# A change to a kernel

A Trainium2 kernel in raw Bass. Each change is traced through the code before it is run; then its result is given, and at the end why.

## The inputs

From the reference program:

~~~python
kernel_name = 'mk_prb_d1_jaxref_r8_148c53'
~~~

The reference program's inputs, by name, type and shape:

~~~text
L0_attn_x: float32 [8, 256, 256]
L0_attn_w_qkv: float32 [768, 256]
L0_attn_b_qkv: float32 [768]
L0_attn_w_o: float32 [256, 256]
L0_attn_b_o: float32 [256]
L0_ffn_gate_w: float32 [64, 256]
L0_ffn_w_gate_up: float32 [64, 352, 256]
L0_ffn_w_down: float32 [64, 256, 176]
L0_ffn_ws_gate_up: float32 [704, 256]
L0_ffn_ws_down: float32 [256, 352]
~~~

## The kernel

This version passes the check below. Parts that the changes do not touch are left out, as marked.

~~~python
import concourse.bass as bass
from concourse import mybir
def block_kernel(nc, x, gate, wqkv, bqk, bvo, wo, wsgu, wsd, wgu, wd, out):
    f32, f32r, bf16, i32, u32 = (mybir.dt.float32, mybir.dt.float32r, mybir.dt.bfloat16,
                                 mybir.dt.int32, mybir.dt.uint32)
    ALU = mybir.AluOpType
    ACT = mybir.ActivationFunctionType
    AX = mybir.AxisListType
    P = 128
    TOK, D = x.shape
    TILES = TOK // P
    B = 8
    SEQ = TOK // B
    H, HD = 16, 16
    DC = D // P
    E = gate.shape[2]
    K = 6
    F = 176
    FH = F // 2
    FS = 2 * F
    SC = FS // FH
    SCALE = float(HD) ** -0.5
    LN_EPS, TOPK_EPS = 1e-5, 1e-20
    SLOTS = 2 * P
    REG = E * SLOTS
    OVT = (TOK * K) // P
    ROW = 272
    C_IDX, C_W, C_TOK = D, D + K, D + 2 * K
    GN, GO = 2 * F, DC * 2 * F
# ... lines 30 to 35 stand in the diff
    place = [(nc.sbuf_base + 63) // 64 * 64]
    def sb(name, shape, dt, at=None):
        n = 2 if dt == bf16 else 4
        for s in shape[1:]:
            n *= s
        where = place[0] if at is None else at[0]
        t = nc.alloc_sbuf_tensor_at(name, shape, dt, offset=where, align_bytes=32)
        if at is None:
            place[0] += (n + 31) // 32 * 32
            assert place[0] <= nc.sbuf_usable_end, (name, place[0])
        else:
            at[0] += (n + 31) // 32 * 32
            assert at[0] <= at[1], (name, at)
        return t
# ... lines 50 to 54 left out
    def within(r, skip=0):
        return [r[0] + skip, r[0] + r[1]]
    ident = sb("ident", [P, P], f32)
    before = sb("before", [P, P], bf16)
    ones = sb("ones", [P, P], bf16)
    iota_e = sb("iota_e", [P, E], f32)
# ... lines 61 to 66 left out
    posi = sb("posi", [P, TILES * K], i32)
    nov_i = sb("nov_i", [P, 2], i32)
# ... lines 69 to 74 left out
    masksum = sb("masksum", [P, E], bf16)
    ovc = sb("ovc", [P, 2, E], f32)
    base = sb("base", [P, TILES, D], f32)
    r_xe = region(TILES * ROW * 4)
    XE = sb("XE", [P, TILES, ROW], f32, within(r_xe))
    r_xt = region(2 * DC * TOK * 4)
    a = within(r_xt)
    XH = sb("XH", [P, DC, TOK], f32r, a)
    XL = sb("XL", [P, DC, TOK], f32r, a)
    r_raw = region(4 * WN * 4)
    raw = sb("raw", [P, 4 * WN], f32, within(r_raw))
    O_GATE, O_QKV = 0, DC * E
    O_WO = O_QKV + DC * 3 * D
    O_SGU = O_WO + DC * D
    O_SD = O_SGU + DC * 2 * FS
    NST = O_SD + SC * D
    WSH = sb("WSH", [P, NST], f32r)
    WSL = sb("WSL", [P, NST], f32r)
    a = within(r_raw)
# ... lines 94 to 107 stand in the diff
    aSTH = sb("aSTH", [FH, 2, SC * P], f32r, a)
    aSTL = sb("aSTL", [FH, 2, SC * P], f32r, a)
    V = sb("V", [P, 2, 2, H, 32], f32)
    stg = [sb(n, [P, 2, SEQ], f32r) for n in ("qhi", "qlo", "khi", "klo")]
    r_at = region(16384)
    a = within(r_at)
    EX = sb("EX", [P, 3, 2 * SEQ], f32, a)
    OTs = sb("OTs", [P, 2, SEQ], f32, a)
# ... lines 116 to 119 left out
    oh = sb("oh", [P, TILES * K, E], bf16, a)
    fill = sb("fill", [P, 2, ROW], f32, a)
# ... lines 122 to 140 left out
    ov_aT = sb("ov_aT", [FH, 2, P], f32, a)
    ov_y = sb("ov_y", [P, D], f32, a)
    ov_c = sb("ov_c", [P, 4], f32, a)
    ov_id = sb("ov_id", [P, 2], i32, a)
    ov_cmp = sb("ov_cmp", [P, OVT, E], f32, within(r_xt))
    ov_e = sb("ov_e", [P, OVT], f32, within(r_xe))
# ... lines 147 to 152 stand in the diff
    ones2_ok = sem("ones2_ok")
    wq_in, w_in0, b_in = sem("wqkv_in"), sem("weights_in"), sem("bias_in")
    const_ok = sem("const_ok")
    var_ok, sqrt_ok, xn_ok = sem("var_ok"), sem("sqrt_ok"), sem("xn_ok")
# ... lines 157 to 163 stand in the diff
    route_ok, fill_in, fill_free = sem("route_ok"), sem("fill_in"), sem("fill_free")
    xbo_ok = sem("x_plus_bo_ok")
    sgu_full, ssilu_ok, sact_ok = sem("shared_gu_full"), sem("shared_silu_ok"), sem("shared_act_ok")
    sat_hi, sat_ok = sem("shared_actT_hi"), sem("shared_actT_ok")
    stg_q, stg_k, qk_w = sem("q_staged"), sem("k_staged"), sem("qk_written")
    qk_in = [sem(f"qk_in{s}") for s in range(3)]
    m_in = [sem(f"m_in{s}") for s in range(3)]
    s_full, max_ok, st_full, exp_ok = sem("s_full"), sem("max_ok"), sem("st_full"), sem("prob_ok")
    pv_ok, ot_ok, norm_ok = sem("pv_ok"), sem("ot_ok"), sem("norm_ok")
    v_ok, m_ok, m_w = sem("v_ok"), sem("m_ok"), sem("m_written")
    ont_ok, base_ok, out_w = sem("onT_ok"), sem("base_ok"), sem("out_written")
    scat_in = sem("rows_scattered")
    w_in = [sem(f"w_in{s}") for s in range(4)]
    r_in = [sem(f"rows_in{s}") for s in range(4)]
    guH_ok, gu_split, wd_split = sem("guH_ok"), sem("gu_split"), sem("wd_split")
    xt_full, xtH_ok, xt_ok = sem("xt_full"), sem("xtH_ok"), sem("xt_ok")
    gu_full, silu_ok, mul_ok = sem("gu_full"), sem("silu_ok"), sem("mul_ok")
    at_full, atH_ok, at_ok = sem("at_full"), sem("atH_ok"), sem("at_ok")
    dn_full, y_ok, scat, y_free = sem("dn_full"), sem("y_ok"), sem("added"), sem("y_free")
    wcol_ok, w_step, dh_ok = sem("wcol_ok"), sem("wcol_step"), sem("down_hi_ok")
    ov_e_ok, ov_in, ov_xT_full, ov_xT_ok = sem("ov_e_ok"), sem("ov_in"), sem("ov_xT_full"), sem("ov_xT_ok")
    ov_gu, ov_silu, ov_mul, ov_at = sem("ov_gu"), sem("ov_silu"), sem("ov_mul"), sem("ov_at")
# ... lines 186 to 211 left out
    uses += [("sY", TILES - 1), ("mT", 0), ("q", 2), ("k", 2)]
# ... lines 213 to 215 left out
    def bank_of(u):
        return PB[A_B[USE[u] % 2]]
    def static(w, off, c, width, lo, n):
        s = off + c * width + lo
# ... lines 220 to 226 stand in the diff
    assert SPARE == SLOTS
    def load_w(sp, c, i, e):
        if e is None:
            sp.wait_ge(gu_split, 4 * i + (c - 3))
            sp.wait_ge(wd_split, 4 * i + (c - 3))
        elif e == 0:
            sp.wait_ge(route_ok, 1)
        o = c * WN
# ... lines 235 to 238 left out
        sp.dma_start(raw[:, o:o + GO], sg_.rearrange("a p n -> (a p) n")).then_inc(w_in[c], 16)
        sp.dma_start(raw[0:FH, o + GO:o + WN], sd_.rearrange("a p n -> (a p) n")).then_inc(w_in[c], 16)
    def load_rows(sp, c, i, e):
        if e is None:
            sp.wait_ge(xt_full, 4 * i + (c - 3))
            sp.wait_ge(wcol_ok, 4 * i + (c - 3))
            src = xs_d[bass.ds((4 * i + c) * SLOTS, SLOTS), :]
        else:
            if e == 0:
# ... lines 248 to 253 stand in the diff
    def _(sp):
        sp.dma_start(base[:, 0:4, :], x_v[:, 0:4, :]).then_inc(x_in[0], 16)
        sp.dma_start(raw[:, O_GATE:O_QKV].rearrange("p (c n) -> p c n", c=DC), gate).then_inc(wq_in, 16)
        sp.dma_start(raw[:, O_QKV:O_WO].rearrange("p (c n) -> p c n", c=DC), wqkv).then_inc(wq_in, 16)
        for g in range(1, 4):
            sp.dma_start(base[:, 4 * g:4 * g + 4, :], x_v[:, 4 * g:4 * g + 4, :]).then_inc(x_in[g], 16)
        sp.dma_start(bq[:, :], bqk).then_inc(b_in, 16)
        sp.dma_start(bv[:, :], bvo[0:1, :].broadcast_to([P, D])).then_inc(b_in, 16)
        sp.dma_start(bo[:, :], bvo[1:2, :].broadcast_to([P, D])).then_inc(b_in, 16)
        sp.dma_start(raw[:, O_WO:O_SGU].rearrange("p (c n) -> p c n", c=DC), wo).then_inc(w_in0, 16)
        sp.dma_start(raw[:, O_SGU:O_SD].rearrange("p (c n) -> p c n", c=DC), wsgu).then_inc(w_in0, 16)
        sp.dma_start(raw[0:FH, O_SD:NST].rearrange("p (c n) -> p c n", c=SC), wsd).then_inc(w_in0, 16)
# ... lines 266 to 268 left out
        def fill_part(i):
            for e in range(per * i, per * i + per):
                sp.dma_start(xs_v[:, e, :, :], fill[:, :, :]).then_inc(fill_in, 16)
# ... lines 272 to 335 left out
        with sp.If(over > 0):
            sp.wait_ge(ov_e_ok, 1)
            with sp.Fori(0, OVT, 1) as j:
                with sp.If(over > j):
# ... lines 340 to 345 left out
                    sp.dma_start(ov_x[:, :], xs_d[bass.ds(j * P + REG, P), :]).then_inc(ov_in, 16)
# ... lines 347 to 349 left out
    def _(pool):
        n = [0]
        def link(ins):
# ... lines 353 to 364 stand in the diff
        link(pool.iota(iota_e[:, :], pattern=[[1, E]], base=0, channel_multiplier=0,
                       allow_small_or_imprecise_dtypes=True))
        link(pool.iota(ecur[:, :], pattern=[[1, 4]], base=-4, channel_multiplier=0,
                       allow_small_or_imprecise_dtypes=True))
        link(pool.memset(XE[:, :, C_TOK + 1:ROW], 0.0))
        link(pool.iota(XE[:, :, C_TOK:C_TOK + 1].bitcast(i32), pattern=[[P, TILES], [0, 1]], base=0,
                       channel_multiplier=1))
        link(pool.memset(V[:, :, :, :, HD:32], 0.0))
        link(pool.memset(V[:, :, :, :, HD:HD + 1], 1.0))
        for s in range(2):
# ... lines 375 to 384 stand in the diff
            xo_v = xs_d[REG:REG + OVT * P, :].rearrange("(j p) c -> p j c", p=P)
            with pool.Fori(0, OVT, 1) as j:
                pool.dma_start(xo_v[:, bass.ds(j, 1), :], fill[:, 0:1, :]).then_inc(ov_add, 16)
            pool.wait_ge(ov_add, 16 * OVT)
        pool.sem_inc(fill_free, 1)
        pool.wait_ge(fill_in, 16 * E)
        for t in range(TILES):
            for k in range(K):
                i = t * K + k
                pool.indirect_dma_start(xs_d, bass.IndirectOffsetOnAxis(ap=posi[:, i:i + 1], axis=0),
                                        XE[:, t, :], None).then_inc(scat_in, 16)
        pool.sem_inc(y_free, 1)
        def add(i, c, first=False, second=False):
# ... lines 398 to 400 left out
            else:
                pool.wait_ge(scat, 128 * i + 32 * c)
                pool.sem_inc(y_free, 1)
            for j in range(2):
                pool.indirect_dma_start(out, bass.IndirectOffsetOnAxis(ap=ids[:, c, j:j + 1], axis=0),
                                        y[:, c, j, :], None, compute_op=ALU.add).then_inc(scat, 16)
# ... lines 407 to 427 left out
    def _(pe):
        def product(dst, lh, ll, rh, rl, first=True, last=True):
            pe.matmul(dst, lhsT=lh, rhs=rh, start=first, stop=False)
            pe.matmul(dst, lhsT=lh, rhs=rl, start=False, stop=False)
            return pe.matmul(dst, lhsT=ll, rhs=rh, start=False, stop=last)
# ... lines 433 to 436 left out
        def xt_tiles(i):
            pe.wait_ge(xn_ok, 2 * i + 2)
            bk = claim(("xt", i))
            for c in range(DC):
                for j in range(2):
                    last = pe.transpose(bk[:, (2 * c + j) * P:(2 * c + j + 1) * P],
                                        in_=XE[:, 2 * i + j, c * P:(c + 1) * P], identity=ident[:, :])
            last.then_inc(a_full, 1)
        def project(which, b):
            u = (which, b)
            bk = claim(u)
            col = 0 if which == "q" else D
            for k in range(2):
                for c in range(DC):
                    last = product(bk[:, k * SEQ:(k + 1) * SEQ],
                                   static(WSH, O_QKV, c, 3 * D, col + k * P, P),
                                   static(WSL, O_QKV, c, 3 * D, col + k * P, P),
                                   XH[:, c, b * SEQ:(b + 1) * SEQ], XL[:, c, b * SEQ:(b + 1) * SEQ],
                                   c == 0, c == DC - 1)
            last.then_inc(a_full, 1)
        def values(b):
            bk = claim(("v", b))
            for j in range(2):
                for c in range(DC):
                    t = slice((2 * b + j) * P, (2 * b + j + 1) * P)
                    last = product(bk[:, j * D:(j + 1) * D], XH[:, c, t], XL[:, c, t],
                                   static(WSH, O_QKV, c, 3 * D, 2 * D, D),
                                   static(WSL, O_QKV, c, 3 * D, 2 * D, D), c == 0, c == DC - 1)
            last.then_inc(a_full, 1)
        def scores(n):
            b, h = divmod(n, H)
            k, lo = h // 2, 64 * (h % 2)
# ... lines 469 to 475 stand in the diff
                last = pe.matmul(PB[S_B[n % 2]][:, j * SEQ:(j + 1) * SEQ],
                                 lhsT=QS[b % 3][lo:lo + 3 * HD, k, j * P:(j + 1) * P],
                                 rhs=KS[b % 3][lo:lo + 3 * HD, k, :], start=True, stop=True)
            last.then_inc(s_full, 1)
        def scores_t(n):
# ... lines 481 to 484 left out
            if n == 0:
                pe.wait_ge(sact_ok, TILES)
# ... lines 487 to 507 left out
        def natural(g):
            pe.wait_ge(ot_ok, g + 1)
            bk = claim(("nt", g))
            for j in range(2):
                last = pe.transpose(bk[:, j * P:(j + 1) * P], in_=OTs[:, g % 2, j * P:(j + 1) * P],
                                    identity=ident[:, :])
            last.then_inc(a_full, 1)
        def neg_max_t(b):
            pe.wait_ge(max_ok, H * (b + 1))
            bk = claim(("mT", b))
            for j in range(2):
                last = pe.transpose(bk[0:H, j * P:(j + 1) * P], in_=mx[:, b % 2, j, :],
                                    identity=ident[:, :])
            last.then_inc(a_full, 1)
        def out_t(b):
            pe.wait_ge(norm_ok, 4 * b + 4)
            bk = claim(("onT", b))
            for c in range(DC):
                for j in range(2):
                    last = pe.transpose(bk[:, (2 * c + j) * P:(2 * c + j + 1) * P],
                                        in_=On[:, b % 2, j, c * P:(c + 1) * P], identity=ident[:, :])
            last.then_inc(a_full, 1)
        def out_proj(b):
            pe.wait_ge(ont_ok, b + 1)
            bk = claim(("o", b))
            for j in range(2):
                for c in range(DC):
                    last = product(bk[:, j * D:(j + 1) * D], OnTH[:, c, j * P:(j + 1) * P],
# ... lines 536 to 575 stand in the diff
            bk = claim(("sT", t))
            for c in range(SC):
                last = pe.transpose(bk[0:FH, c * P:(c + 1) * P], in_=aS[:, t % 2, c * FH:(c + 1) * FH],
                                    identity=ident[:, :])
            last.then_inc(a_full, 1)
        def shared_out(t):
            pe.wait_ge(sat_ok, t + 1)
            bk = claim(("sY", t))
            for c in range(SC):
                last = product(bk[:, 0:D], aSTH[:, t % 2, c * P:(c + 1) * P],
                               aSTL[:, t % 2, c * P:(c + 1) * P],
# ... lines 587 to 601 stand in the diff
        neg_max_t(0)
        project("q", 2)
        project("k", 2)
        for n in range(SLOT_END):
            if n < HEADS:
                scores_t(n)
            if n + LEAD < HEADS:
# ... lines 609 to 643 left out
        def up(i, c, j):
# ... lines 645 to 672 left out
        def step(i, c, first=False, last=False):
# ... lines 674 to 692 left out
        with pe.If(over > 0):
            with pe.Fori(0, OVT, 1) as j:
                with pe.If(over > j):
                    pe.wait_ge(ov_in, 48 * j + 48)
                    for k in range(DC):
                        last = pe.transpose(PB[0][:, k * P:(k + 1) * P], in_=ov_x[:, k * P:(k + 1) * P],
                                            identity=ident[:, :])
# ... lines 700 to 706 left out
                    for k in range(2):
                        last = pe.transpose(PB[2][0:FH, k * P:(k + 1) * P], in_=ov_a[:, 1, k * FH:(k + 1) * FH],
                                            identity=ident[:, :])
# ... lines 710 to 717 left out
    def _(sc):
        def high(u, dst, src):
            sc.wait_ge(a_full, USE[u] + 1)
            return nc.scalar.activation(dst, src, ACT.Copy)
        sc.wait_ge(wq_in, 32)
        nc.scalar.activation(WSH[:, O_GATE:O_WO], raw[:, O_GATE:O_WO], ACT.Copy).then_inc(wsh_ok, 1)
        def square_root(g):
            sc.wait_ge(var_ok, g + 1)
            nc.scalar.activation(rstd[:, 4 * g:4 * g + 4, 1], rstd[:, 4 * g:4 * g + 4, 0], ACT.Sqrt)\
              .then_inc(sqrt_ok, 1)
        def xt_high(i):
# ... lines 729 to 754 stand in the diff
            if b >= 1:
                sc.wait_ge(qk_w, 64 * b)
            sc.wait_ge(a_full, USE[u] + 1)
            for k in range(2):
                last = nc.scalar.activation(stg[s][:, k, :], bank_of(u)[:, k * SEQ:(k + 1) * SEQ],
# ... lines 760 to 773 stand in the diff
              .then_inc(ssilu_ok, 1)
        def shared_actT(t):
            u = ("sT", t)
            if t >= 2:
                sc.wait_ge(a_full, USE[("sY", t - 2)] + 1)
            high(u, aSTH[:, t % 2, :], bank_of(u)[0:FH, :]).then_inc(sat_hi, 1)
# ... lines 780 to 784 left out
        def prob(n):
            sc.wait_ge(st_full, n + 1)
            if n >= 3:
                sc.wait_ge(pv_ok, n - 2)
            elif n == 0:
                sc.wait_ge(route_ok, 1)
            nc.scalar.activation(EX[:, n % 3, :], PB[T_B[n % 2]][:, :], ACT.Exp, scale=SCALE)\
              .then_inc(exp_ok, 1)
        def take_out(g):
            sc.wait_ge(pv_ok, 4 * g + 4)
# ... lines 795 to 854 left out
        def step(i, c, first=False, last=False, tail=False):
# ... lines 856 to 887 left out
    def _(ve):
        n_ = [0]
        def link(ins):
            n_[0] += 1
            ins.then_inc(chain, 1)
            ve.wait_ge(chain, n_[0])
        def low(dst, src, hi):
            return nc.vector.tensor_tensor(dst, src, raw32(hi), ALU.subtract)
# ... lines 896 to 905 left out
        def normalise(g):
            ve.wait_ge(sqrt_ok, g + 1)
            link(nc.vector.reciprocal(rstd[:, 4 * g:4 * g + 4, 2], rstd[:, 4 * g:4 * g + 4, 1]))
            for t in range(4 * g, 4 * g + 4):
                nc.vector.tensor_scalar(XE[:, t, 0:D], base[:, t, :], mv[:, t, 0:1], rstd[:, t, 2:3],
                                        ALU.subtract, ALU.mult).then_inc(xn_ok, 1)
# ... lines 912 to 915 left out
        def xt_low(i):
            u = ("xt", i)
            hi_n[0] += 1
            s = slice(2 * i * P, (2 * i + 2) * P)
            low_of_a(u, XL[:, :, s], bank_of(u)[:, :].rearrange("p (c n) -> p c n", c=DC), XH[:, :, s],
                     a_hi, hi_n[0])
        def stage_low(which, b):
            u = (which, b)
            s = 0 if which == "q" else 2
            hi_n[0] += 1
            ve.wait_ge(a_hi, hi_n[0])
            for k in range(2):
                last = nc.vector.scalar_tensor_tensor(out=stg[s + 1][:, k, :],
                                                      in0=bank_of(u)[:, k * SEQ:(k + 1) * SEQ],
                                                      scalar=bq[:, s + k:s + k + 1],
                                                      in1=raw32(stg[s][:, k, :]), op0=ALU.add,
                                                      op1=ALU.subtract)
            last.then_inc(stg_q if which == "q" else stg_k, 1)
            ve.wait_ge(stg_q if which == "q" else stg_k, b + 1)
            ve.sem_inc(a_free, 1)
# ... lines 936 to 941 stand in the diff
                                    bank_of(u)[:, :].rearrange("p (t h d) -> p t h d", t=2, h=H),
                                    bv[:, :].rearrange("p (a h d) -> p a h d", a=1, h=H)
# ... lines 944 to 953 stand in the diff
        stats(2)
        xt_low(0)
        xt_low(1)
        normalise(2)
        stats(3)
# ... lines 959 to 1051 stand in the diff
                                    ALU.mult).then_inc(sact_ok, 1)
        def shared_low(t):
            u = ("sT", t)
            ve.wait_ge(sat_hi, t + 1)
            low(aSTL[:, t % 2, :], bank_of(u)[0:FH, :], aSTH[:, t % 2, :]).then_inc(sat_ok, 1)
            ve.wait_ge(sat_ok, t + 1)
            ve.sem_inc(a_free, 1)
        def shared_add(t):
# ... lines 1060 to 1062 left out
            nc.vector.tensor_tensor(base[:, t, :], bank_of(u)[:, 0:D], base[:, t, :], ALU.add)\
              .then_inc(a_free, 1)
        def maximum(n):
            b, h = divmod(n, H)
            ve.wait_ge(s_full, n + 1)
            if h == 0 and b >= 2:
                ve.wait_ge(m_ok, b - 1)
            nc.vector.tensor_reduce(mx[:, b % 2, :, h], PB[S_B[n % 2]][:, :]
                                    .rearrange("p (j n) -> p j n", j=2), AX.X, ALU.max, negate=True)\
              .then_inc(max_ok, 1)
# ... lines 1073 to 1086 stand in the diff
            ve.wait_ge(a_full, USE[u] + 1)
            if b >= 1:
                ve.wait_ge(m_w, 16 * b)
            nc.vector.tensor_copy(mTs[:, :], bank_of(u)[0:H, 0:SEQ]).then_inc(m_ok, 1)
            ve.wait_ge(m_ok, b + 1)
            ve.sem_inc(a_free, 1)
        def norm(g):
# ... lines 1094 to 1099 left out
            nc.vector.tensor_tensor(
# ... lines 1101 to 1103 left out
                ALU.mult).then_inc(norm_ok, 1)
            ve.wait_ge(norm_ok, g + 1)
            ve.sem_inc(a_free, 1)
# ... lines 1107 to 1175 left out
        def step(i, c, first=False, last=False, tail=False):
# ... lines 1177 to 1235 left out
def kernel(**inputs):
# ... lines 1237 to 1243 left out
    D = x.shape[1]
    b = a["attn_b_qkv"]
    gu, dn = a["ffn_w_gate_up"], a["ffn_w_down"]
    E, F = gu.shape[0], dn.shape[2]
# ... lines 1248 to 1266 left out
~~~

## The check

Each version is built for the chip and then run in the instruction-level simulator with its race detector on. The run must end, and the outputs must be finite and agree with the reference within bounds. A version can fail by a data race, a semaphore race, a deadlock, NaN or inf, wrong values, a read of memory that it has not written, or a refusal by the build. The simulator fills memory that was never written with NaN and refuses most reads of bytes that still belong to an earlier tile.

## Change 1, to the kernel above

~~~diff
--- before.py
+++ after.py
@@ -30,6 +30,7 @@
     WN = GO + 2 * D
     LEAD = 24
     HEADS = B * H
+    RANK_STEP, LEAD_FROM = 4, TILES - LEAD // 3
     xs_d = nc.dram_tensor("slot_rows", [REG + OVT * P, ROW], f32, kind="Internal").ap()
     qk_d = nc.dram_tensor("qk_parts", [B, 4, 2 * P, SEQ], f32, kind="Internal").ap()
     m_d = nc.dram_tensor("neg_max", [B, H, SEQ], f32, kind="Internal").ap()
@@ -94,14 +95,16 @@
     L = sb("L", [P, TILES, E], f32, a)
     mask = sb("mask", [P, TILES, E], bf16, a)
     run = sb("run", [P, TILES, E], f32, a)
-    prod = sb("prod", [P, 4 * K, E], f32, a)
-    top8 = sb("top8", [P, TILES, 8], f32, within(r_raw, 4 * WN * 4 - 2560))
+    idx8 = sb("idx8", [P, TILES, 8], u32, a)
+    prod = sb("prod", [P, 2, 2 * K, E], f32, a)
+    top8 = sb("top8", [P, TILES, 8], f32, a)
     r_qk = region(3 * 2 * 8 * SEQ * 4)
     a = within(r_qk)
     QS, KS = [], []
     for s in range(3):
         QS.append(sb(f"QS{s}", [P, 8, SEQ], f32r, a))
         KS.append(sb(f"KS{s}", [P, 8, SEQ], f32r, a))
+    LT = sb("LT", [E, TOK], f32, within(r_qk, 2 * 8 * SEQ * 4))
     a = within(r_qk, 2 * 2 * 8 * SEQ * 4)
     sgS = sb("sgS", [P, 2, FS], f32, a)
     aS = sb("aS", [P, 2, FS], f32, a)
@@ -147,6 +150,8 @@
     ov_ei = sb("ov_ei", [P, OVT], i32, within(r_xe, OVT * 4 + 32))
     PB = [nc.alloc_psum_tensor(f"bank{i}", [P, 512], f32) for i in range(8)]
     S_B, T_B, OT_B, A_B = (0, 1), (2, 3), (4, 7), (5, 6)
+    RT_B = S_B + OT_B
+    GT = TILES // 4
     def sem(name):
         return nc.alloc_semaphore(name)
     x_in = [sem(f"x_in{g}") for g in range(4)]
@@ -157,7 +162,11 @@
     chain = sem("vector_chain")
     pchain = sem("pool_chain")
     achain = sem("scalar_chain")
-    wsh_ok, wsl_ok = sem("static_hi_ok"), sem("static_lo_ok")
+    wsh_ok, wsl_ok, wsl2_ok = sem("static_hi_ok"), sem("qkv_lo_ok"), sem("other_lo_ok")
+    lt_full, lt_ok, idx_ok = sem("logitsT_full"), sem("logitsT_ok"), sem("experts_ok")
+    oh_ok, run_ok, prod_ok, prod_free = (sem("onehot_ok"), sem("ranks_ok"), sem("rank_product_ok"),
+                                         sem("rank_product_used"))
+    rank_read = sem("rank_base_read")
     a_full, a_hi, a_free = sem("a_full"), sem("a_hi"), sem("a_free")
     lg_full, lg_ok, dlt_ok, ex_ok = sem("logits_full"), sem("logits_ok"), sem("delta_ok"), sem("exp_ok")
     sum_ok, base_full = sem("masksum_ok"), sem("rank_base_full")
@@ -220,7 +229,7 @@
         return w[:, s:s + n]
     def raw32(ap):
         return ap.bitcast(f32)
-    CONSTS, FILL_OK = 2, 1
+    IDENT_OK, FILL_OK, CONSTS = 1, 2, 3
     x_v = x.rearrange("(t p) c -> p t c", p=P)
     out_v = out[0:TOK, :].rearrange("(t p) c -> p t c", p=P)
     SPARE = out.shape[0] - TOK
@@ -248,6 +257,12 @@
                 sp.wait_ge(scat_in, 16 * TILES * K)
             src = xs_d[e * SLOTS:(e + 1) * SLOTS, :]
         sp.dma_start(xin[:, c, :, :], src.rearrange("(j p) n -> p j n", p=P)).then_inc(r_in[c], 16)
+    def one_hot(engine, g):
+        return engine.tensor_tensor(
+            oh[:, 4 * g * K:4 * (g + 1) * K, :].rearrange("p (t k) e -> p t k e", k=K),
+            iota_e[:, :].rearrange("p (a b e) -> p a b e", a=1, b=1).broadcast_to([P, 4, K, E]),
+            XE[:, 4 * g:4 * g + 4, C_IDX:C_IDX + K].rearrange("p t (k a) -> p t k a", a=1)
+            .broadcast_to([P, 4, K, E]), ALU.is_equal)
     block_cm = nc.Block()
     block = block_cm.__enter__()
     @block.sync
@@ -353,12 +368,12 @@
             n[0] += 1
             ins.then_inc(pchain, 1)
             pool.wait_ge(pchain, n[0])
+        link(pool.memset(ident[:, :], 0.0))
+        pool.affine_select(out=ident[:, :], in_=ident[:, :], compare_op=ALU.not_equal, fill=1.0,
+                           base=0, pattern=[[-1, P]], channel_multiplier=1).then_inc(const_ok, 1)
         link(pool.memset(fill[:, :, :], 0.0))
         pool.iota(fill[:, :, C_TOK:C_TOK + 1].bitcast(i32), pattern=[[P, 2], [0, 1]], base=TOK,
                   channel_multiplier=1).then_inc(const_ok, 1)
-        link(pool.memset(ident[:, :], 0.0))
-        link(pool.affine_select(out=ident[:, :], in_=ident[:, :], compare_op=ALU.not_equal, fill=1.0,
-                                base=0, pattern=[[-1, P]], channel_multiplier=1))
         link(pool.memset(ones[:, :], 1.0))
         link(pool.affine_select(out=before[:, :], in_=ones[:, :], compare_op=ALU.is_gt, fill=0.0,
                                 base=0, pattern=[[1, P]], channel_multiplier=-1))
@@ -375,10 +390,26 @@
             for lo in (32, 96):
                 last = pool.memset(raw32(KS[s][lo:lo + 32, :, :]), 1.0)
         last.then_inc(const_ok, 1)
+        pool.wait_ge(wsh_ok, 2)
+        pool.tensor_tensor(WSL[:, O_WO:O_SD], raw[:, O_WO:O_SD], raw32(WSH[:, O_WO:O_SD]), ALU.subtract)
+        pool.tensor_tensor(WSL[0:FH, O_SD:NST], raw[0:FH, O_SD:NST], raw32(WSH[0:FH, O_SD:NST]),
+                           ALU.subtract).then_inc(wsl2_ok, 1)
         pool.wait_ge(b_in, 48)
         pool.wait_ge(xn_ok, TILES)
         for t in range(TILES):
             pool.tensor_tensor(base[:, t, :], base[:, t, :], bo[:, :], ALU.add).then_inc(xbo_ok, 1)
+        pool.wait_ge(idx_ok, 1)
+        for g in range(2, 4):
+            one_hot(pool, g).then_inc(oh_ok, 1)
+        pool.wait_ge(run_ok, 1)
+        for g in range(TILES // 2):
+            if g >= 2:
+                pool.wait_ge(prod_free, g - 1)
+            pool.tensor_tensor(
+                prod[:, g % 2, :, :].rearrange("p (t k) e -> p t k e", k=K),
+                oh[:, 2 * g * K:2 * (g + 1) * K, :].rearrange("p (t k) e -> p t k e", k=K),
+                run[:, 2 * g:2 * g + 2, :].rearrange("p t (a e) -> p t a e", a=1)
+                .broadcast_to([P, 2, K, E]), ALU.mult).then_inc(prod_ok, 1)
         pool.wait_ge(route_ok, 1)
         over = pool.value_load(nov_i[0:1, 0:1], min_val=0, max_val=OVT)
         with pool.If(over > 0):
@@ -469,7 +500,7 @@
             if h == 0:
                 pe.wait_ge(qk_in[b % 3], 192 * (b // 3 + 1))
             if n == 0:
-                pe.wait_ge(route_ok, 1)
+                pe.wait_ge(rank_read, 1)
             if n >= 2:
                 pe.wait_ge(max_ok, n - 1)
             for j in range(2):
@@ -536,40 +567,58 @@
                                    OnTL[:, c, j * P:(j + 1) * P], static(WSH, O_WO, c, D, 0, D),
                                    static(WSL, O_WO, c, D, 0, D), c == 0, c == DC - 1)
             last.then_inc(a_full, 1)
-        pe.wait_ge(const_ok, CONSTS)
-        for i in range(TILES // 2):
+        def router(g):
+            pe.wait_ge(a_free, 2 * g + 2)
+            tt = slice(g * GT * P, (g + 1) * GT * P)
+            for c in range(DC):
+                last = product(PB[RT_B[g]][0:E, :], static(WSH, O_GATE, c, E, 0, E),
+                               static(WSL, O_GATE, c, E, 0, E), XH[:, c, tt], XL[:, c, tt],
+                               c == 0, c == DC - 1)
+            last.then_inc(lt_full, 1)
+        def logits(g):
+            pe.wait_ge(lt_ok, g + 1)
+            for t in range(GT * g, GT * g + GT):
+                last = pe.transpose(PB[T_B[t // 8]][:, (t % 8) * E:(t % 8 + 1) * E],
+                                    in_=LT[:, t * P:(t + 1) * P], identity=ident[0:E, 0:E])
+            if g % 2:
+                last.then_inc(lg_full, 1)
+        def rank_base():
+            pe.wait_ge(sum_ok, 1)
+            pe.matmul(PB[S_B[0]][:, 0:E], lhsT=before[:, :], rhs=masksum[:, :], start=True, stop=True)
+            pe.matmul(PB[S_B[0]][:, E:2 * E], lhsT=ones[:, :], rhs=masksum[:, :], start=True, stop=True)\
+              .then_inc(base_full, 1)
+        pe.wait_ge(const_ok, IDENT_OK)
+        for i in range(4):
             xt_tiles(i)
         pe.wait_ge(wsl_ok, 1)
-        for t in range(TILES):
-            if t % 2 == 0:
-                pe.wait_ge(a_free, t // 2 + 1)
+        router(0)
+        xt_tiles(4)
+        xt_tiles(5)
+        router(1)
+        logits(0)
+        xt_tiles(6)
+        xt_tiles(7)
+        router(2)
+        logits(1)
+        router(3)
+        project("q", 0)
+        logits(2)
+        logits(3)
+        project("k", 0)
+        project("q", 1)
+        project("k", 1)
+        values(0)
+        pe.wait_ge(wsl2_ok, 1)
+        pe.wait_ge(lg_ok, 2)
+        def shared_up(t, half):
+            if t >= 2:
+                pe.wait_ge(sact_ok, t - 1)
+            bk = PB[(T_B, OT_B)[t % 2][half]]
             for c in range(DC):
                 tt = slice(t * P, (t + 1) * P)
-                last = product(PB[T_B[t // 8]][:, (t % 8) * E:(t % 8 + 1) * E], XH[:, c, tt], XL[:, c, tt],
-                               static(WSH, O_GATE, c, E, 0, E), static(WSL, O_GATE, c, E, 0, E),
-                               c == 0, c == DC - 1)
-            if t % 8 == 7:
-                last.then_inc(lg_full, 1)
-        for b in range(2):
-            project("q", b)
-            project("k", b)
-        values(0)
-        pe.wait_ge(sum_ok, 1)
-        pe.matmul(PB[S_B[0]][:, 0:E], lhsT=before[:, :], rhs=masksum[:, :], start=True, stop=True)
-        pe.matmul(PB[S_B[0]][:, E:2 * E], lhsT=ones[:, :], rhs=masksum[:, :], start=True, stop=True)\
-          .then_inc(base_full, 1)
-        pe.wait_ge(wsl_ok, 2)
-        pe.wait_ge(lg_ok, 2)
-        def shared_up(t):
-            if t >= 2:
-                pe.wait_ge(sact_ok, t - 1)
-            for half in range(2):
-                bk = PB[(T_B, OT_B)[t % 2][half]]
-                for c in range(DC):
-                    tt = slice(t * P, (t + 1) * P)
-                    last = product(bk[:, 0:FS], XH[:, c, tt], XL[:, c, tt],
-                                   static(WSH, O_SGU, c, 2 * FS, half * FS, FS),
-                                   static(WSL, O_SGU, c, 2 * FS, half * FS, FS), c == 0, c == DC - 1)
+                last = product(bk[:, 0:FS], XH[:, c, tt], XL[:, c, tt],
+                               static(WSH, O_SGU, c, 2 * FS, half * FS, FS),
+                               static(WSL, O_SGU, c, 2 * FS, half * FS, FS), c == 0, c == DC - 1)
             last.then_inc(sgu_full, 1)
         def shared_down(t):
             pe.wait_ge(sact_ok, t + 1)
@@ -587,15 +636,24 @@
                                static(WSH, O_SD, c, D, 0, D)[0:FH], static(WSL, O_SD, c, D, 0, D)[0:FH],
                                c == 0, c == SC - 1)
             last.then_inc(a_full, 1)
-        shared_up(0)
+        shared_up(0, 0)
+        shared_up(0, 1)
         n = 0
         for t in range(TILES):
             if t + 1 < TILES:
-                shared_up(t + 1)
+                shared_up(t + 1, 0)
+            if t >= LEAD_FROM:
+                scores(n)
+            if t + 1 < TILES:
+                shared_up(t + 1, 1)
+            if t >= LEAD_FROM:
+                scores(n + 1)
             shared_down(t)
-            while n < min(LEAD, 3 * (t - 6)):
-                scores(n)
-                n += 1
+            if t == RANK_STEP:
+                rank_base()
+            if t >= LEAD_FROM:
+                scores(n + 2)
+                n += 3
             if t:
                 shared_out(t - 1)
         shared_out(TILES - 1)
@@ -729,26 +787,38 @@
             u = ("xt", i)
             high(u, XH[:, :, 2 * i * P:(2 * i + 2) * P],
                  bank_of(u)[:, :].rearrange("p (c n) -> p c n", c=DC)).then_inc(a_hi, 1)
+        def logits_t(g):
+            sc.wait_ge(lt_full, g + 1)
+            nc.scalar.activation(LT[:, g * GT * P:(g + 1) * GT * P], PB[RT_B[g]][0:E, :], ACT.Copy)\
+              .then_inc(lt_ok, 1)
+        def logits(g):
+            sc.wait_ge(lg_full, g + 1)
+            if g == 0:
+                sc.wait_ge(wsl2_ok, 1)
+                sc.wait_ge(wsl_ok, 1)
+            nc.scalar.activation(L[:, 8 * g:8 * g + 8, :],
+                                 PB[T_B[g]][:, :].rearrange("p (t e) -> p t e", t=8), ACT.Copy)\
+              .then_inc(lg_ok, 1)
         square_root(0)
         square_root(1)
-        square_root(2)
         xt_high(0)
         xt_high(1)
-        square_root(3)
-        xt_high(2)
-        xt_high(3)
         sc.wait_ge(w_in0, 48)
         nc.scalar.activation(WSH[:, O_WO:O_SD], raw[:, O_WO:O_SD], ACT.Copy)
         nc.scalar.activation(WSH[0:FH, O_SD:NST], raw[0:FH, O_SD:NST], ACT.Copy).then_inc(wsh_ok, 1)
-        for i in range(4, TILES // 2):
-            xt_high(i)
-        for g in range(2):
-            sc.wait_ge(lg_full, g + 1)
-            if g == 0:
-                sc.wait_ge(wsl_ok, 2)
-            nc.scalar.activation(L[:, 8 * g:8 * g + 8, :],
-                                 PB[T_B[g]][:, :].rearrange("p (t e) -> p t e", t=8), ACT.Copy)\
-              .then_inc(lg_ok, 1)
+        square_root(2)
+        xt_high(2)
+        xt_high(3)
+        square_root(3)
+        logits_t(0)
+        xt_high(4)
+        xt_high(5)
+        logits_t(1)
+        xt_high(6)
+        xt_high(7)
+        logits(0)
+        logits_t(2)
+        logits_t(3)
         def stage(which, b):
             u = (which, b)
             s = 0 if which == "q" else 2
@@ -760,14 +830,16 @@
                                             ACT.Identity, bias=bq[:, s + k:s + k + 1])
             last.then_inc(a_hi, 1)
         sc.wait_ge(b_in, 48)
-        for b in range(2):
-            stage("q", b)
-            stage("k", b)
+        stage("q", 0)
+        logits(1)
+        stage("k", 0)
+        stage("q", 1)
+        stage("k", 1)
         sc.wait_ge(dlt_ok, 1)
         nc.scalar.activation(run[:, :, :], run[:, :, :], ACT.Exp)
         nc.scalar.activation(XE[:, :, C_W:C_W + K], XE[:, :, C_W:C_W + K], ACT.Exp).then_inc(ex_ok, 1)
         def shared_act(t):
-            sc.wait_ge(sgu_full, t + 1)
+            sc.wait_ge(sgu_full, 2 * t + 1)
             if t >= 2:
                 sc.wait_ge(sact_ok, t - 1)
             nc.scalar.activation(sgS[:, t % 2, :], PB[(T_B, OT_B)[t % 2][0]][:, 0:FS], ACT.Silu)\
@@ -936,6 +1008,8 @@
         def values(b):
             u = ("v", b)
             ve.wait_ge(a_full, USE[u] + 1)
+            if b == 0:
+                ve.wait_ge(const_ok, CONSTS)
             if b >= 2:
                 ve.wait_ge(pv_ok, H * (b - 1))
             nc.vector.tensor_tensor(V[:, b % 2, :, :, 0:HD],
@@ -944,10 +1018,9 @@
                                     .broadcast_to([P, 2, H, HD]), ALU.add).then_inc(v_ok, 1)
             ve.wait_ge(v_ok, b + 1)
             ve.sem_inc(a_free, 1)
-        ve.wait_ge(const_ok, CONSTS)
         stats(0)
+        normalise(0)
         stats(1)
-        normalise(0)
         ve.wait_ge(wsh_ok, 1)
         low(WSL[:, O_GATE:O_WO], raw[:, O_GATE:O_WO], WSH[:, O_GATE:O_WO]).then_inc(wsl_ok, 1)
         normalise(1)
@@ -959,93 +1032,125 @@
         xt_low(2)
         xt_low(3)
         normalise(3)
-        ve.wait_ge(wsh_ok, 2)
-        low(WSL[:, O_WO:O_SD], raw[:, O_WO:O_SD], WSH[:, O_WO:O_SD])
-        low(WSL[0:FH, O_SD:NST], raw[0:FH, O_SD:NST], WSH[0:FH, O_SD:NST]).then_inc(wsl_ok, 1)
-        for i in range(4, TILES // 2):
-            xt_low(i)
-        idx8 = prod[:, 0:2, :].rearrange("p a (b c) -> p (a b) c", c=8).bitcast(u32)
-        for t in range(TILES):
-            if t % 8 == 0:
-                ve.wait_ge(lg_ok, t // 8 + 1)
-            link(nc.vector.max(top8[:, t, :], L[:, t, :]))
-            last = nc.vector.max_index(idx8[:, t, :], top8[:, t, :], L[:, t, :])
-        link(last)
-        link(nc.vector.tensor_copy(XE[:, :, C_IDX:C_IDX + K], idx8[:, :, 0:K]))
-        nc.vector.tensor_tensor(run[:, :, :], L[:, :, :], top8[:, :, 0:1].broadcast_to([P, TILES, E]),
-                                ALU.subtract)
-        nc.vector.tensor_tensor(XE[:, :, C_W:C_W + K], top8[:, :, 0:K],
-                                top8[:, :, 0:1].broadcast_to([P, TILES, K]), ALU.subtract)\
-          .then_inc(dlt_ok, 1)
-        for g in range(4):
-            link(nc.vector.tensor_tensor(
-                oh[:, 4 * g * K:4 * (g + 1) * K, :].rearrange("p (t k) e -> p t k e", k=K),
-                iota_e[:, :].rearrange("p (a b e) -> p a b e", a=1, b=1).broadcast_to([P, 4, K, E]),
-                XE[:, 4 * g:4 * g + 4, C_IDX:C_IDX + K].rearrange("p t (k a) -> p t k a", a=1)
-                .broadcast_to([P, 4, K, E]), ALU.is_equal))
+        xt_low(4)
+        xt_low(5)
+        xt_low(6)
+        xt_low(7)
+        w6 = XE[:, :, C_W:C_W + K]
+        def largest(g):
+            ve.wait_ge(lg_ok, g + 1)
+            for t in range(8 * g, 8 * g + 8):
+                last = nc.vector.max(top8[:, t, :], L[:, t, :])
+            link(last)
+            for t in range(8 * g, 8 * g + 8):
+                last = nc.vector.max_index(idx8[:, t, :], top8[:, t, :], L[:, t, :])
+            link(last)
+        def differences():
+            nc.vector.tensor_tensor(run[:, :, :], L[:, :, :], top8[:, :, 0:1].broadcast_to([P, TILES, E]),
+                                    ALU.subtract)
+            nc.vector.tensor_tensor(w6, top8[:, :, 0:K], top8[:, :, 0:1].broadcast_to([P, TILES, K]),
+                                    ALU.subtract).then_inc(dlt_ok, 1)
+        def masks(g):
             if g == 1:
-                stage_low("q", 0)
-                stage_low("k", 0)
+                ve.wait_ge(oh_ok, 2)
+            t = slice(8 * g, 8 * g + 8)
+            with nc.allow_low_precision("counts up to 16 are exact"):
+                link(nc.vector.tensor_reduce(
+                    mask[:, t, :], oh[:, 8 * g * K:8 * (g + 1) * K, :].rearrange("p (t k) e -> p t e k", k=K),
+                    AX.X, ALU.add))
+        def mask_sum():
+            with nc.allow_low_precision("counts up to 16 are exact"):
+                nc.vector.tensor_reduce(masksum[:, :], mask[:, :, :].rearrange("p t e -> p e t"), AX.X,
+                                        ALU.add).then_inc(sum_ok, 1)
+        def softmax():
+            ve.wait_ge(ex_ok, 1)
+            link(nc.vector.tensor_reduce(top8[:, :, 0], run[:, :, :], AX.X, ALU.add))
+            link(nc.vector.reciprocal(top8[:, :, 1], top8[:, :, 0]))
+            link(nc.vector.tensor_tensor(w6, w6, top8[:, :, 1:2].broadcast_to([P, TILES, K]), ALU.mult))
+            link(nc.vector.tensor_reduce(top8[:, :, 2], w6, AX.X, ALU.add))
+            link(nc.vector.tensor_scalar_add(top8[:, :, 3], top8[:, :, 2], TOPK_EPS))
+            link(nc.vector.reciprocal(top8[:, :, 4], top8[:, :, 3]))
+            link(nc.vector.tensor_tensor(w6, w6, top8[:, :, 4:5].broadcast_to([P, TILES, K]), ALU.mult))
+        tiles_i = L[:, 0, :].bitcast(i32)
+        def ranks(first, end):
+            if first == 0:
+                ve.wait_ge(base_full, 1)
+                nc.vector.tensor_copy(run[:, 0, :], PB[S_B[0]][:, 0:E])
+                link(nc.vector.tensor_scalar(tiles_i, PB[S_B[0]][:, E:2 * E], float(SLOTS - P + 1), 0.0,
+                                             ALU.subtract, ALU.max))
+                ve.sem_inc(rank_read, 1)
+            for t in range(max(first, 1), end):
+                link(nc.vector.tensor_tensor(run[:, t, :], run[:, t - 1, :], mask[:, t - 1, :], ALU.add))
+        OVC = (E - 1).bit_length() % 2
+        def overflow():
+            link(nc.vector.tensor_scalar(tiles_i, tiles_i, 7, None, ALU.logical_shift_right))
+            link(nc.vector.tensor_copy(ovc[:, 0, :], tiles_i))
+            link(nc.vector.tensor_copy(L[:, 1, :], ovc[:, 0, :]))
+            cur, sh = 0, 1
+            while sh < E:
+                nc.vector.tensor_copy(ovc[:, 1 - cur, 0:sh], ovc[:, cur, 0:sh])
+                link(nc.vector.tensor_tensor(ovc[:, 1 - cur, sh:E], ovc[:, cur, sh:E],
+                                             ovc[:, cur, 0:E - sh], ALU.add))
+                cur, sh = 1 - cur, 2 * sh
+            assert cur == OVC
+            nc.vector.tensor_copy(nov_i[:, 0:1], ovc[:, OVC, E - 1:E])
+            link(nc.vector.tensor_tensor(L[:, 2, :], ovc[:, OVC, :], L[:, 1, :], ALU.subtract))
+            link(nc.vector.tensor_scalar(L[:, 3, :], L[:, 2, :], float(P), float(REG - SLOTS), ALU.mult,
+                                         ALU.add))
+            link(nc.vector.scalar_tensor_tensor(out=L[:, 4, :], in0=iota_e[:, :], scalar=-float(SLOTS),
+                                                in1=L[:, 3, :], op0=ALU.mult, op1=ALU.add))
+        def correct():
+            corr = L[:, 5:5 + 8, :]
+            for g in range(2):
+                r = run[:, 8 * g:8 * g + 8, :]
+                link(nc.vector.scalar_tensor_tensor(out=corr, in0=r, scalar=float(SLOTS),
+                                                    in1=L[:, 4:5, :].broadcast_to([P, 8, E]),
+                                                    op0=ALU.is_ge, op1=ALU.mult))
+                link(nc.vector.tensor_tensor(r, r, corr, ALU.add))
+            ve.sem_inc(run_ok, 1)
+        def slots(g):
+            ve.wait_ge(prod_ok, g + 1)
+            nc.vector.tensor_reduce(L[:, 13, 0:2 * K], prod[:, g % 2, :, :], AX.X, ALU.add)\
+              .then_inc(prod_free, 1)
+            ve.wait_ge(prod_free, g + 1)
+            link(nc.vector.scalar_tensor_tensor(
+                out=posi[:, 2 * g * K:2 * (g + 1) * K].rearrange("p (t k) -> p t k", k=K),
+                in0=XE[:, 2 * g:2 * g + 2, C_IDX:C_IDX + K], scalar=float(SLOTS),
+                in1=L[:, 13, 0:2 * K].rearrange("p (t k) -> p t k", k=K), op0=ALU.mult, op1=ALU.add))
+            if g == TILES // 2 - 1:
+                ve.sem_inc(route_ok, 1)
+        def routing(t):
+            if t == 0:
+                for g in range(2):
+                    last = one_hot(nc.vector, g)
+                link(last)
+            elif t in (1, 2):
+                masks(t - 1)
+            elif t == 3:
+                mask_sum()
+                softmax()
+            elif t == RANK_STEP + 1:
+                ranks(0, 8)
+            elif t == RANK_STEP + 2:
+                ranks(8, TILES)
+            elif t == RANK_STEP + 3:
+                overflow()
+                correct()
+            elif RANK_STEP + 4 <= t < RANK_STEP + 8:
+                for g in range(2):
+                    slots(2 * (t - RANK_STEP - 4) + g)
+        largest(0)
+        stage_low("q", 0)
+        largest(1)
+        nc.vector.tensor_copy(XE[:, :, C_IDX:C_IDX + K], idx8[:, :, 0:K]).then_inc(idx_ok, 1)
+        differences()
+        stage_low("k", 0)
         stage_low("q", 1)
         stage_low("k", 1)
         values(0)
-        with nc.allow_low_precision("counts up to 16 are exact"):
-            link(nc.vector.tensor_reduce(mask[:, :, :], oh[:, :, :].rearrange("p (t k) e -> p t e k", k=K),
-                                         AX.X, ALU.add))
-            nc.vector.tensor_reduce(masksum[:, :], mask[:, :, :].rearrange("p t e -> p e t"), AX.X,
-                                    ALU.add).then_inc(sum_ok, 1)
-        ve.wait_ge(ex_ok, 1)
-        w6 = XE[:, :, C_W:C_W + K]
-        link(nc.vector.tensor_reduce(top8[:, :, 0], run[:, :, :], AX.X, ALU.add))
-        link(nc.vector.reciprocal(top8[:, :, 1], top8[:, :, 0]))
-        link(nc.vector.tensor_tensor(w6, w6, top8[:, :, 1:2].broadcast_to([P, TILES, K]), ALU.mult))
-        link(nc.vector.tensor_reduce(top8[:, :, 2], w6, AX.X, ALU.add))
-        link(nc.vector.tensor_scalar_add(top8[:, :, 3], top8[:, :, 2], TOPK_EPS))
-        link(nc.vector.reciprocal(top8[:, :, 4], top8[:, :, 3]))
-        link(nc.vector.tensor_tensor(w6, w6, top8[:, :, 4:5].broadcast_to([P, TILES, K]), ALU.mult))
-        ve.wait_ge(base_full, 1)
-        link(nc.vector.tensor_copy(run[:, 0, :], PB[S_B[0]][:, 0:E]))
-        for t in range(1, TILES):
-            link(nc.vector.tensor_tensor(run[:, t, :], run[:, t - 1, :], mask[:, t - 1, :], ALU.add))
-        tiles_i = L[:, 0, :].bitcast(i32)
-        link(nc.vector.tensor_scalar(tiles_i, PB[S_B[0]][:, E:2 * E], float(SLOTS - P + 1), 0.0,
-                                     ALU.subtract, ALU.max))
-        link(nc.vector.tensor_scalar(tiles_i, tiles_i, 7, None, ALU.logical_shift_right))
-        link(nc.vector.tensor_copy(ovc[:, 0, :], tiles_i))
-        link(nc.vector.tensor_copy(L[:, 1, :], ovc[:, 0, :]))
-        cur, sh = 0, 1
-        while sh < E:
-            nc.vector.tensor_copy(ovc[:, 1 - cur, 0:sh], ovc[:, cur, 0:sh])
-            link(nc.vector.tensor_tensor(ovc[:, 1 - cur, sh:E], ovc[:, cur, sh:E], ovc[:, cur, 0:E - sh],
-                                         ALU.add))
-            cur, sh = 1 - cur, 2 * sh
-        OVC = cur
-        nc.vector.tensor_copy(nov_i[:, 0:1], ovc[:, OVC, E - 1:E])
-        link(nc.vector.tensor_tensor(L[:, 2, :], ovc[:, OVC, :], L[:, 1, :], ALU.subtract))
-        link(nc.vector.tensor_scalar(L[:, 3, :], L[:, 2, :], float(P), float(REG - SLOTS), ALU.mult, ALU.add))
-        link(nc.vector.scalar_tensor_tensor(out=L[:, 4, :], in0=iota_e[:, :], scalar=-float(SLOTS),
-                                            in1=L[:, 3, :], op0=ALU.mult, op1=ALU.add))
-        corr = L[:, 5:5 + 8, :]
-        for g in range(2):
-            r = run[:, 8 * g:8 * g + 8, :]
-            link(nc.vector.scalar_tensor_tensor(out=corr, in0=r, scalar=float(SLOTS),
-                                                in1=L[:, 4:5, :].broadcast_to([P, 8, E]),
-                                                op0=ALU.is_ge, op1=ALU.mult))
-            link(nc.vector.tensor_tensor(r, r, corr, ALU.add))
-        for g in range(4):
-            link(nc.vector.tensor_tensor(
-                prod[:, :, :].rearrange("p (t k) e -> p t k e", k=K),
-                oh[:, 4 * g * K:4 * (g + 1) * K, :].rearrange("p (t k) e -> p t k e", k=K),
-                run[:, 4 * g:4 * g + 4, :].rearrange("p t (a e) -> p t a e", a=1)
-                .broadcast_to([P, 4, K, E]), ALU.mult))
-            link(nc.vector.tensor_reduce(L[:, 13, 0:4 * K], prod[:, :, :], AX.X, ALU.add))
-            link(nc.vector.scalar_tensor_tensor(
-                out=posi[:, 4 * g * K:4 * (g + 1) * K].rearrange("p (t k) -> p t k", k=K),
-                in0=XE[:, 4 * g:4 * g + 4, C_IDX:C_IDX + K], scalar=float(SLOTS),
-                in1=L[:, 13, 0:4 * K].rearrange("p (t k) -> p t k", k=K), op0=ALU.mult, op1=ALU.add))
-        ve.sem_inc(route_ok, 1)
         def shared_mul(t):
             ve.wait_ge(ssilu_ok, t + 1)
+            ve.wait_ge(sgu_full, 2 * t + 2)
             if t >= 2:
                 ve.wait_ge(a_full, USE[("sT", t - 2)] + 1)
             nc.vector.tensor_tensor(aS[:, t % 2, :], sgS[:, t % 2, :], PB[(T_B, OT_B)[t % 2][1]][:, 0:FS],
@@ -1073,14 +1178,19 @@
         shared_mul(0)
         n = 0
         for t in range(TILES):
+            if t >= LEAD_FROM:
+                maximum(n)
             if t + 1 < TILES:
                 shared_mul(t + 1)
+            if t >= LEAD_FROM:
+                maximum(n + 1)
             shared_low(t)
-            while n < min(LEAD, 3 * (t - 6)):
-                maximum(n)
-                n += 1
             if t:
                 shared_add(t - 1)
+            if t >= LEAD_FROM:
+                maximum(n + 2)
+                n += 3
+            routing(t)
         shared_add(TILES - 1)
         def neg_max(b):
             u = ("mT", b)
~~~

### Trace

1. Hunks in diff order.
- Constants `RANK_STEP=4`, `LEAD_FROM=8`.
- r_raw: new `idx8`, reshaped `prod`, moved `top8`.
- r_qk: new `LT` at skip 16384.
- `RT_B=(0,1,4,7)`, `GT=4`.
- Nine new semaphores; `wsl_ok` loses its second increment to `wsl2_ok`.
- `IDENT_OK, FILL_OK, CONSTS = 1, 2, 3`.
- Shared `one_hot` helper.
- Pool: ident first, then low parts of WSL, half the one-hots, and the products.
- PE: `scores(0)` waits `rank_read`; transposed router; `shared_up` by halves; new loop order.
- ACT: `logits_t`, reordering, and a `2t+1` wait.
- VE: const wait moved into `values(0)`; routing cut into steps.

2. Sizes. The PSUM view of eight tiles in 512 columns gives E=64; D=256, FH=88. r_raw is 4·1216·4 = 19456 bytes. L 4096, mask 2048, run 4096, idx8 512, prod 6144, top8 512 sum to 17408, so they fit. `LT` takes 2048·4 = 8192 bytes at r_qk 16384..24576, which is exactly QS1, on 64 partitions. `sgS` begins at 32768, clear of it.

3. Could L, top8 or prod overwrite raw while it is read? Raw is read by ACT (WSH), VE (`WSL[:, O_GATE:O_WO]`) and Pool. ACT's `logits(0)` waits `wsl2_ok` 1 and `wsl_ok` 1 before writing L. VE writes top8 and idx8 after `lg_ok`, and later writers follow. Those two waits cover every raw reader.

4. Is the DMA into QS1 ordered after the transposes that read LT? `project("q", 1)` is issued after `logits(3)`. The Trainium skill's TensorE page says matmuls complete in program order, so a_full for q1 implies the LT reads ended. ACT's stage, VE's `stage_low` and then `stg_q` 2 follow. The q1 data cannot be staged before that. The load lines are left out; the data they need comes through this chain.

5. Constants. const_ok is 1 after ident, 2 after fill, 3 after the KS memsets, all from Pool. ident's memset is linked before `affine_select`; PE waits 1. `before`, `ones` and `iota_e` are read by VE and PE after `values(0)` waited 3, PE's use being through `sum_ok`.
The harder one is KS rows 32..63 and 96..127: Pool memsets them, and the q/k load covers rows up to lo+47. VE's `stage_low("q",0)` and `("k",0)` now precede the wait for 3. Does anything else order them? ACT's `stage("q", 0)` stands after `logits(0)`, which waits `wsl2_ok`; Pool increments that after the memsets on its in-order queue. Every core finishes its memset share before its share of the subtraction. Thus stg_q and stg_k follow the memsets.

6. Prologue by hand. `router(0)` waits a_free 2 (xt0, xt1 hold tiles 0..3); router(1) 4, router(2) 6, router(3) 8. ACT: xt_high 0,1, WSH, sqrt 2, xt_high 2,3, sqrt 3, logits_t(0). VE reaches stats(2) before `xt_low(0)`, so sqrt 2 is fed; stats(3) precedes `xt_low(2)`, so sqrt 3 is fed. xt4 needs xn_ok 10 from normalise(2), xt6 needs 14 from normalise(3).
PE `logits(0)` waits lt_ok 1, `logits(1)` 2, then lg_full 1. ACT has done logits_t(0) and (1) and xt_high(7) before `logits(0)`, while PE has done xt7 before `logits(1)`. ACT then takes lt_full 3 and 4. PE `router(3)` needs a_free 8, all from xt_low. q0 needs 7. `logits(2)`, `(3)` give lg_full 2, and ACT's `logits(1)` comes after stage q0, whose a_full was raised earlier. No cycle.

7. Router operands. The product has stationary [128,64] and moving [128,512], giving [64,512], one bank. The terms are WH·XH, WH·XL, WL·XH, the same three as before. Transposing LT [64,128] with `ident[0:E, 0:E]`, both f32, gives [128,64]. Bank 2 holds tiles 0..7 and is read only after lg_full 1, while PE goes on to bank 3. Banks 0,1,4,7 are read by ACT before lg_ok 2, which PE waits on before shared work.

8. Shared halves. sgu_full is 2t+1 after half 0 and 2t+2 after half 1. ACT's silu waits 2t+1 and VE's mul 2t+2. Tile t+2 reuses a bank after `sact_ok` t+1, which follows silu and mul of t. Silu of half 0 runs beside matmuls in another bank.

9. Routing order on VE. `largest` links the last of eight `max` before the `max_index` set. At t=0 one-hots 0,1; t=1 mask 0; t=2 waits oh_ok 2 from Pool; t=3 masksum, softmax; PE's `rank_base` at its t=4 waits that. VE t=3 needs shared_up(4), sT3 and sY2, all in PE's t=3 or earlier. t=5 reads bank 0, then `rank_read`. Both readers precede the linked instruction's completion, so `scores(0)` at t=8 may overwrite bank 0.
OVC: 63 has 6 bits, giving 0; six doublings also give cur 0, so the assert holds. L[:,0] survives from t=5 to t=7.

10. Products. g=0,1 free; g=2 waits prod_free 1; g=7 waits 6. VE `slots` 0..7 run at t=8..11, two each, with prod_ok 1..8; posi slices are 12 wide and cover 96. Pool reads its own one-hots: oh_ok, VE's masks and run_ok stand between, so the GpSimd page's cross-core warning does not bite. `prod_ok` orders Pool's last reads of oh and run before `route_ok`, which gates EX and raw reload.

11. Operands on Pool: SBUF only, subtraction into f32r, is_equal into bf16, mult of bf16 by f32, at most three free dims. The same forms ran on VE. The Trainium skill does not say whether GpSimd refuses is_equal or f32r output; this stays a residual doubt.

12. Loop with scores. t=8: PE up(9,0), s0, up(9,1), s1, down(8), s2 (max_ok 1), out(7). VE max0, mul(9), max1, low(8), add(7), max2, slots 0,1. Each VE wait is met by an earlier PE item. t=9: s3 needs max_ok 2, s4 needs 3; max2 is ahead of Pool-dependent slots. t=15: n reaches 24 = LEAD. The trip t=13 needs qk_in[1].

13. Scores no longer wait `route_ok`. Could `mx` alias oh, or sync hold the q/k load behind `route_ok`? Both lines are left out, so neither can be charged. PE's read of `nov_i` follows max_ok from VE after t=7's overflow step.

14. Weighing: no fault is found in printed lines. The riskiest access is the q/k load over the KS memset rows, closed by `sc.wait_ge(wsl2_ok, 1)` ahead of `stage("q", 0)`; next is LT over QS1, closed by PE order. Remaining risk is sync's unseen order and Pool operand rules. The forecast is a pass.

Verdict before the run: it passes the check (chance of passing: 77 in 100).

### Result

The version was refused by the build.

~~~text
AssertionError: tensor_tensor on nc.gpsimd: is_equal with in0 dt.float32, in1 dt.float32 and out dt.bfloat16 has no Pool-engine datapath: with a floating-point out the Pool engine runs only pow, or add, subtract and mult on floating-point inputs (neuron-cc: NCC_IBIR766 "the Pool engine only supports pow/add/subtract/mult for float TensorTensor", or NCC_IXCG966 / NCC_IXCG083 when in0 is a 32- or 64-bit integer); use nc.vector.tensor_tensor
  line 1374, in kernel: block_kernel(nc, *ts, out)
  line 364, in block_kernel: @block.gpsimd
  line 403, in _: one_hot(pool, g).then_inc(oh_ok, 1)
  line 261, in one_hot: return engine.tensor_tensor(
~~~

## Trying a fix

The message refuses a `tensor_tensor` on `nc.gpsimd` that runs `is_equal` on two float32 inputs into bfloat16: with a floating-point output, Pool runs only pow, add, subtract and mult. The change set this off with `one_hot(pool, g).then_inc(oh_ok, 1)`, where `iota_e` and `XE` are f32 and `oh` is bf16. Step 11 left just this as a doubt. The comparison needs the Vector engine, which the message names; `routing(0)` already builds groups 0 and 1 there with the same helper. Groups 2 and 3 join them before `link(last)`, so both masks follow all four. `idx_ok` then guards the Vector reads of the indices, and `oh_ok` has no user left. Pool's other printed `tensor_tensor` calls use subtract, add or mult on floats.

~~~diff
--- before.py
+++ after.py
@@ -165,6 +165,5 @@
     wsh_ok, wsl_ok, wsl2_ok = sem("static_hi_ok"), sem("qkv_lo_ok"), sem("other_lo_ok")
     lt_full, lt_ok, idx_ok = sem("logitsT_full"), sem("logitsT_ok"), sem("experts_ok")
-    oh_ok, run_ok, prod_ok, prod_free = (sem("onehot_ok"), sem("ranks_ok"), sem("rank_product_ok"),
-                                         sem("rank_product_used"))
+    run_ok, prod_ok, prod_free = sem("ranks_ok"), sem("rank_product_ok"), sem("rank_product_used")
     rank_read = sem("rank_base_read")
     a_full, a_hi, a_free = sem("a_full"), sem("a_hi"), sem("a_free")
@@ -399,7 +398,4 @@
         for t in range(TILES):
             pool.tensor_tensor(base[:, t, :], base[:, t, :], bo[:, :], ALU.add).then_inc(xbo_ok, 1)
-        pool.wait_ge(idx_ok, 1)
-        for g in range(2, 4):
-            one_hot(pool, g).then_inc(oh_ok, 1)
         pool.wait_ge(run_ok, 1)
         for g in range(TILES // 2):
@@ -1052,6 +1048,4 @@
                                     ALU.subtract).then_inc(dlt_ok, 1)
         def masks(g):
-            if g == 1:
-                ve.wait_ge(oh_ok, 2)
             t = slice(8 * g, 8 * g + 8)
             with nc.allow_low_precision("counts up to 16 are exact"):
@@ -1122,5 +1116,6 @@
         def routing(t):
             if t == 0:
-                for g in range(2):
+                ve.wait_ge(idx_ok, 1)
+                for g in range(4):
                     last = one_hot(nc.vector, g)
                 link(last)
~~~

No `tensor_tensor` comparison is left on Pool, and the refused call came after the f32r subtractions, whose calls were therefore accepted. All four one-hots finish before the masks through `link(last)`, and Pool's products read them only after `run_ok`. The new wait on `idx_ok` is met by an earlier Vector instruction, so it adds no cycle. The remaining risk is a fault that the refusal hid: the mixed bf16 and f32 product on Pool, or an ordering in left-out lines. A pass is likelier than not. Chance of passing: 74 in 100.

The patched version failed with a data race.

~~~text
RaceCondition: Serialization hazard (Pool instruction with Q7 core 0 writing SBUF partitions 32-47 then Pool instruction with Q7 core 2 writing SBUF partitions 32-47): the earlier instruction is Pool instruction #20 and engine Pool is only synchronized with Pool instructions through #17 when the current instruction issues; two Q7 cores both reading, or both writing, the same 16 SBUF partitions at the same time can corrupt data and hang the Pool engine (seen on trn2 hardware). Make the Pool engine wait for the earlier instruction's completion before it issues the current one.
Earlier instruction:
I-643 :  PL Memset out=[dt.float32@KS1_85_set+65536:[[2048, 32], [1, 2048]]] mode=Const constant=1065353216 
Current instruction:
[cut]
~~~

### A second try, on top of the first

The build accepts the version now, so the first fault is gone, and another that it hid shows. Instruction #20, a memset of `KS1` from partition 32, has Q7 core 0 writing 32-47, since cores are counted from the start partition. Pool is synchronized only through #17 when core 2 of a later instruction writes 32-47. That text is cut; it is likely the 128-partition write to `WSL[:, O_WO:O_SD]`. The change put it after `pool.wait_ge(wsh_ok, 2)`, which comes from Scalar work and follows no `KS` memset. Before, Pool's next printed write stood behind `xn_ok`, whose Vector work had waited for `CONSTS`. Step 5 wrongly gave each core the same partitions in both. The repair has to supply the memsets' completion: Pool waits for `const_ok` 3, raised by the last memset.

~~~diff
--- before.py
+++ after.py
@@ -390,4 +390,5 @@
                 last = pool.memset(raw32(KS[s][lo:lo + 32, :, :]), 1.0)
         last.then_inc(const_ok, 1)
+        pool.wait_ge(const_ok, CONSTS)
         pool.wait_ge(wsh_ok, 2)
         pool.tensor_tensor(WSL[:, O_WO:O_SD], raw[:, O_WO:O_SD], raw32(WSH[:, O_WO:O_SD]), ALU.subtract)
~~~

All the `KS` memsets start at 32 or 96 and span 32 partitions, so cores 0 and 1 run them in order, and the last one's completion covers the others. Pool itself raises `const_ok` to 3 before the wait, so no cycle arises. Every printed Pool compute instruction after it starts at partition 0, which keeps the core mapping the same. A further race in the new routing order or in left-out lines may still show. Chance of passing: 77 in 100.

The patched version passed the check.

The run confirms that the two patches together pass the check; the patched version was not run on a chip. They cure the two reported faults. The first gives up part of the change, since Pool no longer builds groups 2 and 3 of `oh` beside Vector's work. The second holds the `WSL` subtractions until the memsets end; a completion wait through `pchain` after the last memset would be another form, which was not run. The moved `idx_ok` wait was not tested alone. The current instruction is cut from the race message; that it is a `WSL` subtraction is read from the order of Pool's lines. The second try says that step 5 gave each core the same partitions in both instructions, but step 5 names no core's partitions. Its sentence that every core finishes its memset share before its share of the subtraction holds, and so does the order of the load that it draws from it.

## Why change 1 failed

The first rule comes from the build message: with a floating-point output, Pool's `tensor_tensor` runs only pow, or add, subtract and mult on floating-point inputs. A comparison is none of these. In the earlier passing kernel the same comparison stood on `nc.vector.tensor_tensor` for all four groups, and that choice of engine kept it legal.

The second rule is about order: a Pool compute instruction counts its Q7 cores from its operand's start partition, so one that starts elsewhere can put a different core on the same 16 partitions. Program order does not hold those cores apart, and the hazard is real on trn2. A wait on the earlier instruction's completion does.

On a chip. The build refuses this version, so no program exists and nothing reaches a chip.

The trace in hindsight. Step 11 went wrong. It listed "is_equal into bf16" among Pool's operands, added "The same forms ran on VE", and left it as "a residual doubt". Legality on one engine says nothing of another. The printed helper showed the ALU operation, and the `sb` lines showed f32, f32 and bf16, so the question about `one_hot(pool, g)` could be put exactly; the build message answers it. Step 14 then ranked a memory access as the riskiest, though this operand question was one of the two that it left open, beside sync's unseen order.

Step 5 missed the second fault. It asked whether the `KS` memsets precede the load, and answered that rightly from each core finishing its own share first. It did not ask whether two cores could write the same partitions at once. A share is counted from the start partition, and the memsets start at 32 and 96 while the first subtraction starts at 0, so the shares differ. Moving the wait for `CONSTS` into `values(0)` called for a second question: which later Pool writes had that wait protected through `xn_ok`, and does the new subtraction stand behind it?

To carry over. When an elementwise instruction moves from the Vector engine to Pool, check its ALU operation together with its input and output dtypes against what Pool's form of that instruction accepts. In this build a float-output `tensor_tensor` on Pool takes add, subtract, mult or pow, and no comparison. Then compare its start partition with those of the Pool instructions in front of it. Where the starts differ so that two different cores read, or write, the same 16 partitions, the earlier instruction's completion has to be ensured by a wait, directly or through a chain of waits, or by an explicit drain. The `KS` memsets at 32 and 96 start apart but share no partitions, and need no wait between them.
